# A change to a kernel

A Trainium2 kernel in raw Bass. Each change is traced through the code before it is run; then its result is given, and at the end why.

## The inputs

From the reference program:

~~~python
kernel_name = 'mk_seq_postln_d2_jaxref_r8_d6b08e'
~~~

The reference program's inputs, by name, type and shape:

~~~text
L0_attn_embedding: float32 [4, 1024, 128]
L0_attn_Wq: float32 [128, 128]
L0_attn_bq: float32 [128]
L0_attn_Wk: float32 [128, 128]
L0_attn_bk: float32 [128]
L0_attn_Wv: float32 [128, 128]
L0_attn_bv: float32 [128]
L0_attn_Wo: float32 [128, 128]
L0_attn_bo: float32 [128]
L0_ffn_wqkv: float32 [2, 128, 1536]
L0_ffn_q_scale: float32 [2, 64]
L0_ffn_k_scale: float32 [2, 64]
L0_ffn_wo: float32 [2, 512, 128]
L0_ffn_ln_g: float32 [2, 128]
L0_ffn_ln_b: float32 [2, 128]
L0_ffn_w1: float32 [2, 128, 682]
L0_ffn_b1: float32 [2, 682]
L0_ffn_w2: float32 [2, 341, 128]
L0_ffn_b2: float32 [2, 128]
L1_attn_ln_w: float32 [128]
L1_attn_ln_b: float32 [128]
L1_attn_w_q: float32 [128, 128]
L1_attn_w_kv: float32 [128, 256]
L1_attn_w_o: float32 [128, 128]
L1_attn_theta: float32 []
L1_ffn_w_gate: int32 [384, 128]
L1_ffn_w_up: int32 [384, 128]
L1_ffn_w_down: int32 [128, 384]
~~~

## The kernel

This version passes the check below. Parts that the changes do not touch are left out, as marked.

~~~python
from contextlib import ExitStack
import numpy as np
import concourse.bass as bass
from concourse import mybir
ACT = mybir.ActivationFunctionType
ALU = mybir.AluOpType
AX = mybir.AxisListType
F32 = mybir.dt.float32
BF16 = mybir.dt.bfloat16
I32 = mybir.dt.int32
P = 128
B = 4
S = 1024
# ... lines 14 to 16 left out
CH = 512
CT = CH // P
# ... lines 19 to 24 left out
WH = 8
WD = 64
INNER = WH * WD
WINDOW = 64
KEYS = WINDOW + P
PAIRS = WH // 2
HALF = WH // 2
HIDDEN = 341
# ... lines 33 to 41 left out
    def __init__(self, eng, sem, per, i, passed=None):
        self.eng, self.sem, self.per, self.i, self.n, self.passed = eng, sem, per, i, 0, passed
# ... lines 44 to 53 left out
class Scope:
# ... lines 55 to 57 left out
    def sb(self, name, shape, dt=F32):
        return self.ctx.enter_context(self.nc.sbuf_tensor(f"{self.tag}_{name}", shape, dt))
    def ps(self, name, shape, dt=F32):
        return self.ctx.enter_context(self.nc.psum_tensor(f"{self.tag}_{name}", shape, dt))
    def sem(self, name):
        handle = self.nc.alloc_semaphore(name=f"{self.tag}_{name}")
        if not self.handles:
            self.signals.callback(self.clear)
        self.handles.append(handle)
        return handle
# ... lines 68 to 71 left out
    def sems(self, name, n=2):
        return [self.sem(f"{name}{k}") for k in range(n)]
# ... lines 74 to 76 left out
class Landing:
    def __init__(self, s, name, per):
        self.sems, self.count = s.sems(name), 16 * per
    def all(self, eng):
        for sem in self.sems:
            eng.wait_ge(sem, self.count)
class Kept:
    LOADS = 8 + 2 * (5 + 14) + 5 + 3
    def __init__(self, nc, ctx, early):
        s = Scope(nc, ctx, "kept")
        self.nc = nc
        self.ident_in, self.arrived, self.ready = s.sem("ident_in"), s.sem("arrived"), s.sem("ready")
        self.ident = s.sb("ident", [P, P])
        self.wqkv = s.sb("wqkv", [P, 3 * D])
        self.wo = s.sb("wo", [P, D])
        self.gain, self.bias = s.sb("gain", [P, 1]), s.sb("bias", [P, 1])
        self.raw = s.sb("raw", [P, 3, 3 * P], I32)
        self.cast = s.sb("cast", [P, 3, 3 * P])
        self.angles_in, self.tables_ready, self.trig_ready, self.rope_ready = (
# ... lines 96 to 101 left out
        self.pos = s.sb("pos", [P, S // P])
        self.basef = s.sb("basef", [P, HD // 2])
        self.hi16 = s.sb("hi16", [P, 1], BF16)
        self.ang = s.sb("ang", [P, 4, S // P, HD // 2])
        self.trig = s.sb("trig", [P, 2, S // P, HD // 2])
        self.rt = s.sb("rt", [P, 4, S // P, HD])
        self.rope = s.sb("rope", [P, 2, S])
# ... lines 109 to 116 left out
        self.mixer_in = {"N": s.sb("N", [P, 2, CT, D]), "HT": s.sb("HT", [P, 2, CH]), "mhalf": s.sb("mhalf", [P, CT]),
                         "stats": s.sb("stats", [P, CT, 6]), "mv": s.sb("mv", [P, 2, 2, CT, 2])}
        self.mixer_in.update({n: s.sb(n, [P, 2, 2, CT]) for n in ("veps", "rstd", "shift")})
# ... lines 120 to 123 left out
        self.wo0 = s.sb("wo0", [P, D])
        self.bo0 = s.sb("bo0", [P, D])
        self.local = [{"wqkv": s.sb(f"wqkv{n}", [P, 3 * INNER]), "wo": s.sb(f"lwo{n}", [P, PAIRS, D]),
                       "scales": s.sb(f"scales{n}", [P, 2, WD]), "tab": s.sb(f"tab{n}", [P, 4, S // P, WD])} for n in range(2)]
        self.ffn = [{"wg": s.sb(f"wg{n}", [P, HIDDEN]), "wu": s.sb(f"wu{n}", [P, HIDDEN]), "wd": s.sb(f"wd{n}", [P, 3, D]),
                     "own": s.sb(f"own{n}", [P, 8]), "b2r": s.sb(f"b2r{n}", [P, D])} for n in range(2)]
        self.rows = s.sb("rows", [P, 2, S // P, H, HD])
    def load_ident(self, eng, a):
        eng.dma_start(self.ident[:, :], a["ident"]).then_inc(self.ident_in, 16)
    def load(self, eng, a, share):
        def bring(dst, src):
            eng.dma_start(dst, src).then_inc(self.arrived, 16)
        if share == 0:
            bring(self.wo0[:, :], a["L0_attn_Wo"])
# ... lines 138 to 172 left out
    def prepare_tables(self, pool, layer):
        pool.wait_ge(self.arrived, 16 * self.LOADS)
        nc, half_d, k = self.nc, WD // 2, self.local[layer]
        for z in range(2):
            cos, sin = k["tab"][:, 2 * z, :, :], k["tab"][:, 2 * z + 1, :, :]
            g = k["scales"][:, z, :].rearrange("p (a d) -> p a d", a=1)
            nc.gpsimd.tensor_tensor(cos, cos, g.broadcast_to([P, S // P, WD]), ALU.mult).then_inc(self.ready, 1)
# ... lines 180 to 245 left out
    def spread_rows(self, pool):
        pool.wait_ge(self.rope_ready, 8)
        for z in range(2):
            one = self.rt[:, z].rearrange("p t (a d) -> p t a d", a=1)
            self.nc.gpsimd.tensor_copy(self.rows[:, z], one.broadcast_to([P, S // P, H, HD])).then_inc(self.spread, 1)
# ... lines 251 to 338 left out
        last = nc.vector.bn_stats(stats[:, t, :], x[:, t, :])
# ... lines 340 to 342 left out
        last = nc.vector.bn_aggr(mv[:, t, :], stats[:, t, :])
    st.then_wait(last)
    return nc.vector.tensor_scalar(veps[:, :], mv[:, :, 1], EPS, None, ALU.add)
def phase_l0_project(nc, s, kept, a, x, wq, bq, wk, bk, wv, bv, q_parts, k_parts, v_all, zero_rows, zeros_d, operands):
    CHUNKS = T // CH
    BATCHES = B - 1
    Q, K, V = operands
    SCALE = float(HD) ** -0.5
    with s.ctx:
        ident, bvr = kept.ident, kept.mixer_in["N"][:, 0, 0, :]
        w = {n: s.sb("w" + n, [P, D]) for n in "qkv"}
        bias = {n: s.sb("b" + n, [P, 1]) for n in "qk"}
        bqs = s.sb("bqs", [P, 1])
        X = s.sb("X", [P, 2, CT, D])
        XT = s.sb("XT", [P, 2, CH])
        F = {n: s.sb("f" + n, [P, 2, CH]) for n in "qk"}
        R = s.sb("R", [P, CH])
        PT = {n: s.sb("pt" + n, [P, 2, 3, CH], BF16) for n in "qk"}
        pT = [s.ps(f"pT{j}", [P, CH]) for j in range(2)]
        pM = {n: [s.ps(f"p{n}{j}", [P, CH]) for j in range(2)] for n in "qkv"}
        qk_in, v_in = s.sem("qk_in"), s.sem("v_in")
        zeroed = s.sem("zeroed")
        bias_scaled = s.sem("bias_scaled")
        cleared = s.sem("cleared")
        first_in, batch_in = s.sem("first_in"), s.sem("batch_in")
        x_in = s.sems("x_in")
        x_turned = s.sem("x_turned")
        xt_ready = s.sem("xt_ready")
        made = {n: s.sem("made" + n) for n in "qkv"}
        taken = {n: s.sem("taken" + n) for n in "qkv"}
        split = {n: s.sem("split" + n) for n in "qk"}
        stored = {n: s.sems("stored" + n) for n in "qk"}
        dve_step = s.sem("dve_step")
        with nc.Block() as block:
            RUNS = [(0, 3), (3, 2), (5, 1)]
            def keys_of(eng, b, signal, cols=slice(0, S)):
                for part, (band, n) in enumerate(RUNS):
                    first = GROUP_ROWS * (b // GB) + band * HD
                    of_head = k_parts[part:part + 1, 0:HD, b * S + cols.start:b * S + cols.stop]
# ... lines 382 to 402 left out
            def _(sp):
# ... lines 404 to 439 left out
                sp.wait_ge(batch_in, 16 * (2 * len(RUNS) * B - 2 * len(RUNS)))
                sp.wait_ge(zeroed, 16 * len(zero_rows))
            @block.tensor
            def _(pe):
# ... lines 444 to 450 left out
                def project(c):
                    pe.wait_ge(xt_ready, c + 1)
                    for n in "qk":
                        if c > 1:
                            pe.wait_ge(taken[n], c - 1)
                        nc.tensor.matmul(pM[n][c % 2][:, :], w[n][:, :], XT[:, c % 2, :], start=True, stop=True).then_inc(made[n], 1)
# ... lines 457 to 463 left out
                    last.then_inc(made["v"], 1)
# ... lines 465 to 473 left out
            def _(act):
# ... lines 475 to 478 left out
                def take_turned(c):
                    act.wait_ge(x_turned, c + 1)
                    if c > 1:
                        act.wait_ge(made["v"], c - 1)
                    nc.scalar.copy(XT[:, c % 2, :], pT[c % 2][:, :]).then_inc(xt_ready, 1)
# ... lines 484 to 488 left out
                for c in range(CHUNKS):
                    j = c % 2
                    for n, b, scale in (("q", bqs, SCALE), ("k", bias["k"], 1.0)):
                        act.wait_ge(made[n], c + 1)
# ... lines 493 to 498 left out
                    act.wait_ge(made["v"], c + 1)
# ... lines 500 to 540 left out
class ProjectTail:
# ... lines 542 to 544 left out
    def __init__(self, nc, s, kept, attn, x_in_d, x_out_d, landing, following, pX, pS):
        self.nc, self.kept, self.attn, self.landing, self.following = nc, kept, attn, landing, following
# ... lines 547 to 549 left out
        self.room, self.AT = kept.mixer_in, kept.mixer_in["HT"]
        self.pX, self.pY = pX, [None] * self.HALF + [pS[y // 2][:, y % 2, :] for y in range(4)]
        self.x_in = s.sems("x_in", len(self.ORDER))
        (self.half_set, self.turned, self.at_ready, self.made, self.biased, self.added, self.var_ready, self.rstd_ready,
         self.shift_ready, self.normed, self.stats_step, self.stats_passed) = (
            s.sem(n) for n in "half_set turned at_ready made biased added var_ready rstd_ready shift_ready z_normed stats_step stats_passed".split())
    def banks(self, slot):
        for i in range(self.HALF):
            self.pY[i] = self.pX[slot][:, :]
        return [self.pX[(slot + 1) % 3], self.pX[(slot + 2) % 3]]
# ... lines 560 to 562 left out
    def store(self, sp):
        for i, c in enumerate(self.ORDER):
            if i == 2:
                sp.wait_ge(self.landing.sems[0], 16)
                self.following.load(sp)
            sp.wait_ge(self.normed, i + 1)
            sp.dma_start(self.out_rows[c // 2, c % 2], self.chunks[:, c]).then_inc(self.landing.sems[i % 2], 16)
    def gpsimd(self, pool):
        r = self.room
        nc = self.nc
        nc.gpsimd.memset(r["mhalf"][:, :], -0.5).then_inc(self.half_set, 1)
# ... lines 574 to 578 left out
        for i in range(len(self.ORDER)):
# ... lines 580 to 583 left out
            nc.gpsimd.tensor_tensor(r["rstd"][:, 0, j], r["veps"][:, 0, j], r["mhalf"][:, :], ALU.pow).then_inc(self.rstd_ready, 1)
    def turn(self, pe, i, pT):
        c = self.ORDER[i]
        if i > 1:
            pe.wait_ge(self.at_ready, i - 1)
        for t in range(CT):
            last = self.nc.tensor.transpose(pT[i % 2][:, t * P:(t + 1) * P], self.attn[:, c * CT + t, :], self.kept.ident[:, :])
        last.then_inc(self.turned, 1)
    def project(self, pe, i):
        pe.wait_ge(self.at_ready, i + 1)
# ... lines 594 to 598 left out
        last.then_inc(self.made, 1)
    def take(self, eng, copy, i, pT):
        eng.wait_ge(self.turned, i + 1)
        if i > 1:
            eng.wait_ge(self.made, i - 1)
        copy(self.AT[:, i % 2, :], pT[i % 2][:, :]).then_inc(self.at_ready, 1)
# ... lines 605 to 618 left out
    def add(self, dve, i):
        r, j, x = self.room, i % 2, self.chunks[:, self.ORDER[i]]
        dve.wait_ge(self.made, i + 1)
        dve.wait_ge(self.biased, i + 1)
        self.nc.vector.tensor_tensor(x, self.pY[i].rearrange("p (t d) -> p t d", t=CT), x, ALU.add).then_inc(self.added, 1)
# ... lines 624 to 687 left out
def phase_l0_heads(nc, s, ended, kept, a, q_parts, k_parts, v_all, attn, operands, x_out_d, landing, following):
    UNITS = 2 * H
    NT = S // P
    HQ = S // 2
# ... lines 692 to 694 left out
    RING = 3
# ... lines 696 to 701 left out
    with s.ctx:
        ident = kept.ident
        Q, K, V = operands
        E = [s.sb(f"E{j}", [P, B, HQ]) for j in range(SLOTS)]
# ... lines 706 to 709 left out
        negp = [s.sb(f"negp{j}", [MAX_ROWS * ROWS, P], BF16) for j in range(2)]
        O = s.sb("O", [P, HQ])
        OS = s.sb("OS", [P, HQ])
        inv = s.sb("inv", [P, QT, B])
        last_inv = s.sb("last_inv", [P, QT, B])
        ones = s.sb("ones", [P, 1])
        minus = s.sb("minus", [P, 1])
        pS = [s.ps(f"pS{j}", [P, 2, HQ]) for j in range(2)]
        pX = [s.ps(f"pX{j}", [P, S // 2]) for j in range(RING)]
        pO = s.ps("pO", [P, HQ])
        loaded = s.sems("loaded", R)
        v_ready = s.sems("v_ready", R)
        scored = s.sems("scored")
        exped = s.sems("exped")
        summed = s.sems("summed", SLOTS)
        crossed = s.sem("crossed")
        topped = s.sem("topped")
        folded = s.sems("folded")
        neg_turned = s.sems("neg_turned")
        neg_high = s.sem("neg_high")
        neg_parted = s.sems("neg_parted")
        constants = s.sem("constants")
        neg_split = s.sems("neg_split")
        neg_stored = s.sems("neg_stored")
# ... lines 734 to 752 left out
        class Banks:
            def __init__(self):
                self.at, self.last = 0, ["top"] * RING
            def take(self, kind="top"):
                slot, held = self.at % RING, self.last[-RING]
                back = RING - 1 - sum(k != "top" for k in self.last[len(self.last) - RING:])
                self.at += 1
                self.last.append(kind)
                return slot, held, back
# ... lines 762 to 767 left out
        with nc.Block() as block:
# ... lines 769 to 878 left out
            def _(pe):
                banks = Banks()
                turned = [None, None]
                def bank(kind, tops):
                    slot, held, back = banks.take(kind)
                    if held == "neg":
                        pe.wait_ge(neg_split[turned[0].z], turned[0].h + 1)
                    elif held == "out":
                        pe.wait_ge(o_taken, turned[1].n + 1)
# ... lines 888 to 977 left out
                pT = tail.banks(banks.at % RING)
# ... lines 979 to 988 left out
            def _(act):
                banks = Banks()
# ... lines 991 to 996 left out
                def take_neg(m):
# ... lines 998 to 1001 left out
                    nc.scalar.copy(negp[m.z][:, :], pX[slot][0:MAX_ROWS * ROWS, 0:P]).then_inc(neg_split[m.z], 1)
                def take_out(n):
# ... lines 1004 to 1006 left out
                    nc.scalar.copy(OS[:, :], pX[slot][:, :]).then_inc(o_taken, 1)
# ... lines 1008 to 1010 left out
                def unit(n, before, after, after2):
                    for g in range(NT):
                        act.wait_ge(summed[g % SLOTS], (NT // SLOTS) * n.n + g // SLOTS)
                        for k in range(2):
                            act.wait_ge(scored[k], NT * n.n + g + 1)
                            nc.scalar.activation(E[g % SLOTS][:, 2 * k:2 * k + 2, :], pS[k][:, :, :], ACT.Exp).then_inc(exped[k], 1)
# ... lines 1017 to 1032 left out
                pT = tail.banks(banks.at % RING)
# ... lines 1034 to 1036 left out
            def _(dve):
                banks = Banks()
                def top(m, q):
                    if q == 0:
                        dve.wait_ge(folded[m.z], m.h)
                    for k in range(2):
                        slot, _, _ = banks.take()
                        dve.wait_ge(crossed, TOPS * m.n + 2 * q + k + 1)
                        nc.vector.tensor_reduce(top2[m.z][:, ROW_ORDER[q], k:k + 1], pX[slot][:, :], AX.X, ALU.max).then_inc(topped, 1)
# ... lines 1046 to 1084 left out
class LocalStart:
    def __init__(self, nc, s, kept, x_pad):
        self.nc, self.kept, self.x_pad = nc, kept, x_pad
        tiles = kept.rows[:, :, :, :, :].rearrange("p z t h d -> p z t (h d)")
        self.Hs, self.HT, self.Y = tiles[:, 0, 0:4, :], tiles[:, 1, 0:3, :], tiles[:, 1, 4:6, :]
        self.h_in = s.sems("h_in", 4)
        self.turned, self.ht_ready = s.sem("turned"), s.sem("ht_ready")
# ... lines 1092 to 1096 left out
    def turn(self, pe, bank):
        pe.wait_ge(self.h_in[0], 32)
        self.nc.tensor.transpose(bank[:, 0:P], self.Hs[:, 0, :], self.kept.ident[:, :]).then_inc(self.turned, 1)
    def take(self, act, bank):
        act.wait_ge(self.turned, 1)
        self.nc.scalar.copy(self.HT[:, 0, :], bank[:, 0:P]).then_inc(self.ht_ready, 1)
# ... lines 1103 to 1108 left out
class FfnFeed:
    def __init__(self, nc, room, s, mids, first_rows, weights):
        self.nc, self.mids, self.first_rows, self.weights = nc, mids, first_rows, weights
        self.room = {n: room.sb(n, shape) for n, shape in (
            ("H", [P, 2, CT, D]), ("X0", [P, 2, CT, D]), ("X1", [P, 2, CT, D]), ("HT", [P, 2, CH]), ("mhalf", [P, CT]),
            ("stats", [P, CT, 6]), ("mv", [P, 2, 2, CT, 2]), ("veps", [P, 2, 2, CT]), ("rstd", [P, 2, 2, CT]))}
        self.h_in, self.x_in = s.sems("h_in_f"), s.sems("x_in_f")
        self.mhalf_set, self.in_step, self.stats_passed = s.sem("mhalf_set_f"), s.sem("in_step"), s.sem("stats_passed")
        self.var_in, self.rstd_in, self.h_normed, self.turned, self.ht_ready = (
            s.sem(n) for n in ("var_in", "rstd_in", "h_normed", "turned_f", "ht_ready_f"))
    CHUNKS = T // CH
# ... lines 1120 to 1128 left out
    def load_h(self, sp, n):
        layer, nn = n // self.CHUNKS, n % self.CHUNKS
        if n >= 2:
            sp.wait_ge(self.turned, n - 1)
# ... lines 1133 to 1136 left out
    def load_x(self, sp, n):
        layer, nn = n // self.CHUNKS, n % self.CHUNKS
        for r, x in enumerate(self.residuals(layer)):
            sp.dma_start(self.room[f"X{r}"][:, n % 2], self.rows(x, nn)).then_inc(self.x_in[n % 2], 16)
    def halves(self, pool):
        self.nc.gpsimd.memset(self.room["mhalf"][:, :], -0.5).then_inc(self.mhalf_set, 1)
        pool.wait_ge(self.mhalf_set, 1)
    def power(self, pool, n):
        r = self.room
        pool.wait_ge(self.var_in, n + 1)
        self.nc.gpsimd.tensor_tensor(r["rstd"][:, 0, n % 2], r["veps"][:, 0, n % 2], r["mhalf"][:, :], ALU.pow).then_inc(self.rstd_in, 1)
# ... lines 1148 to 1171 left out
def phase_layers(nc, tensors, signals, kept, start, arrived, feed, pad, into_mixer, ended):
    NT = S // P
    RING = 4
    LAYERS = 2
    ALL = LAYERS * TILES
    CHUNKS = T // CH
    KT = -(-HIDDEN // P)
# ... lines 1179 to 1181 left out
    mhalf = s.sb("mhalf", [P, 2 * WH])
    X = s.sb("X", [P, 2, D])
    Hs, HT, Y = start.Hs, start.HT, start.Y
# ... lines 1185 to 1188 left out
    C = s.sb("C", [P, 2, 2, INNER])
    N = s.sb("N", [P, 2, 2, INNER])
    V = s.sb("V", [P, 2, INNER])
    VA = s.sb("VA", [P, 2, INNER])
    QT = s.sb("QT", [P, PAIRS, P])
    KTT = s.sb("KT", [P, PAIRS, 2, 2, WINDOW])
    nb = s.sb("nb", [P, 2, WH])
    tot, rec = (s.sb(n, [P, WH]) for n in ("tot", "rec"))
    E = s.sb("E", [P, 2, PAIRS, P])
    ET = s.sb("ET", [P, 2, PAIRS, P])
    OT = s.sb("OT", [P, PAIRS, P])
    G = [s.sb(f"G{k}", [P, CH]) for k in range(KT)]
    U = [s.sb(f"U{k}", [P, 2, CH]) for k in range(KT)]
    FY = s.sb("FY", [P, 2, CT, D])
    stats = s.sb("stats", [P, CT, 6])
    mv = s.sb("mv", [P, 2, CT, 2])
    veps, rstd, shift = (s.sb(n, [P, 2, CT]) for n in ("veps", "rstd", "shift"))
    pS = [s.ps(f"pS{u}", [P, 2, PAIRS, P]) for u in range(2)]
    pQK = s.ps("pQK", [P, 2, INNER])
    pV = s.ps("pV", [P, INNER])
    pO = s.ps("pO", [P, PAIRS, P])
    banks = [[pS[u][:, z, :, :].rearrange("p a c -> p (a c)") for z in range(2)] for u in range(2)] + [[pQK[:, z, :] for z in range(2)]]
    pY = pO[:, :, :].rearrange("p a c -> p (a c)")
    token_rows = kept.token_rows[:, :, :].rearrange("p (c t) d -> p c t d", t=CT)
    s = signals
    mhalf_set = s.sem("mhalf_set")
    cleared, least_set = s.sem("cleared"), s.sem("least_set")
    h_in, turned, ht_ready = start.h_in, start.turned, start.ht_ready
    x_in, stored = s.sems("x_in"), s.sems("stored")
    v_low, v_high = s.sems("v_low"), s.sems("v_high")
    (qk_made, v_made, v_ready, squared, summed, clamped, inv_ready, spun,
     added, rotated, qk_turned, q_ready, k_ready, scored, biased, weighed, ot_ready, y_made, y_ready) = (
        s.sem(n) for n in "qk_made v_made v_ready squared summed clamped inv_ready spun "
        "added rotated qk_turned q_ready k_ready scored biased weighed ot_ready y_made y_ready".split())
    exped, inverted, scaled, e_turned, et_ready = (s.sems(n) for n in "exped inverted scaled e_turned et_ready".split())
    made, gated, hid_ready = (s.sem(n) for n in ("made", "gated", "hid_ready"))
    down_made, down_taken, var_out, rstd_out, shift_out, done = (
        s.sem(n) for n in ("down_made", "down_taken", "var_out", "rstd_out", "shift_out", "done"))
    out_step, out_passed, x_summed = (s.sem(n) for n in ("out_step", "out_passed", "x_summed"))
    x_stored = s.sems("x_stored")
# ... lines 1229 to 1238 left out
    class Chunk:
# ... lines 1240 to 1244 left out
        def pair(self, k):
# ... lines 1246 to 1258 left out
        before = [(m, j) for m in range(n, -1, -1) for j in range(KT - 1, -1, -1) if (m, j) < (n, k) and CHUNK[m].pair(j) == p]
# ... lines 1260 to 1263 left out
    def run(layer, n, *ops):
        for op, offset, *rest in ops:
            if 0 <= n + offset < TILES:
                op(Tile(TILES * layer + n + offset), *rest)
# ... lines 1268 to 1271 left out
    with nc.Block() as block:
        @block.sync
        def _(sp):
# ... lines 1275 to 1305 left out
            def store_x(n):
                sp.wait_ge(down_taken, n + 1)
                sp.dma_start(feed.rows(pad["l0"][:, 1:1 + S, :], n), token_rows[:, n]).then_inc(x_stored[n % 2], 16)
# ... lines 1309 to 1349 left out
        def _(pe):
            def turn(t):
                if t.k == 0:
                    return
                pe.wait_ge(h_in[t.ring], 32 * (t.per(RING) + 1))
                reach(pe, ht_ready, t.k)
                if t.kk == 0:
                    n, k = [(m, j) for m in range(CHUNKS) for j in range(KT) if CHUNK[m].pair(j) == 2][-1]
                    pe.wait_ge(hid_ready, KT * n + k + 1)
                    dst = pQK[:, 0, 0:P]
                elif t.kk < 3:
                    if t.layer:
                        pe.wait_ge(feed.ht_ready, CHUNKS * t.layer)
# ... lines 1363 to 1368 left out
                nc.tensor.transpose(dst, Hs[:, t.ring, :], ident[:, :]).then_inc(turned, 1)
            def qk(t):
                pe.wait_ge(ht_ready, t.k + 1)
# ... lines 1372 to 1375 left out
            def v(t):
                reach(pe, v_ready, t.k)
                if t.kk == 0:
                    pe.wait_ge(ht_ready, t.k + 3)
                nc.tensor.matmul(pV[:, :], HT[:, t.turn, :], t.wqkv[:, 2 * INNER:3 * INNER], start=True, stop=True).then_inc(v_made, 1)
# ... lines 1381 to 1458 left out
                nc.tensor.matmul(banks[p][0][0:rows, :], m.wg[:, k * P:k * P + rows], feed.room["HT"][:, m.u, :], start=True, stop=True)
                nc.tensor.matmul(banks[p][1][0:rows, :], m.wu[:, k * P:k * P + rows], feed.room["HT"][:, m.u, :], start=True, stop=True)\
# ... lines 1461 to 1636 left out
        def _(pool):
# ... lines 1638 to 1652 left out
            def root(t):
                pool.wait_ge(clamped, t.k + 1)
                reach(pool, rotated, t.k)
                nc.gpsimd.tensor_tensor(inv[:, :], ss[:, :], mhalf[:, :], ALU.pow).then_inc(inv_ready, 1)
# ... lines 1657 to 1663 left out
            def power_out(n):
# ... lines 1665 to 1667 left out
                nc.gpsimd.tensor_tensor(rstd[:, m.u], veps[:, m.u], feed.room["mhalf"][:, :], ALU.pow).then_inc(rstd_out, 1)
# ... lines 1669 to 1696 left out
        def _(dve):
# ... lines 1698 to 1719 left out
            def take_v(t):
# ... lines 1721 to 1724 left out
                nc.vector.tensor_copy(V[:, t.u, :], pV[:, :]).then_inc(v_ready, 1)
# ... lines 1726 to 1739 left out
            def add_x(t):
# ... lines 1741 to 1743 left out
                nc.vector.tensor_tensor(Y[:, t.u, :], pO[:, 0, :], X[:, t.u, :], ALU.add).then_inc(y_ready, 1)
            def feed_take(n):
                m = CHUNK[n]
                dve.wait_ge(feed.turned, n + 1)
                reach(dve, made, KT * (n - 1))
                nc.vector.tensor_scalar(feed.room["HT"][:, m.u, :], m.turned_in(), m.own[:, 2 * KT:2 * KT + 1], m.own[:, 2 * KT + 1:2 * KT + 2],
                                        ALU.mult, ALU.add).then_inc(feed.ht_ready, 1)
            def hidden(n, k):
                m, rows = CHUNK[n], width[k]
                dve.wait_ge(gated, KT * n + k + 1)
                reach(dve, down_made, n - 1)
                nc.vector.scalar_tensor_tensor(U[k][0:rows, m.u, :], banks[m.pair(k)][1][0:rows, :], m.own[0:rows, KT + k:KT + k + 1],
                                               G[k][0:rows, :], ALU.add, ALU.mult).then_inc(hid_ready, 1)
            def add_rows(n):
# ... lines 1758 to 1763 left out
                nc.vector.tensor_tensor(dst, pY.rearrange("p (t d) -> p t d", t=CT), feed.room["X0"][:, m.u], ALU.add).then_inc(down_taken, 1)
# ... lines 1765 to 1806 left out
            def forward(layer):
# ... lines 1808 to 1838 left out
                if following:
                    run(layer + 1, -1, (spin, 2, 0))
# ... lines 1841 to 1844 left out
                if following:
                    run(layer + 1, -1, (spin, 2, 1), (sum_squares, 2), (take_v, 1), (clamp, 2))
# ... lines 1847 to 1852 left out
                forward(layer)
class IntStart:
    def __init__(self, nc, s, sems, kept, hidden):
        self.nc, self.kept, self.hidden, self.KT = nc, kept, hidden, hidden // P
# ... lines 1857 to 1872 stand in the diff
        if n > 0:
            pe.wait_ge(self.ht_ready, n)
        for t in range(CT):
            last = self.nc.tensor.transpose(bank[:, t * P:(t + 1) * P], self.rows[:, n, t, :], ident[:, :])
        last.then_inc(self.turned, 1)
    def take(self, dve, bank, n=0):
        dve.wait_ge(self.turned, n + 1)
        self.nc.vector.tensor_copy(self.room["HT"][:, n % 2, :], bank).then_inc(self.ht_ready, 1)
def phase_ffn(nc, s, start, ended, kept, weights, c, gate, hidden, ln, norm_out, by_act, x_out_d=None, arrived=None, landing=None, following=None):
    KT = -(-hidden // P)
    width = [min(P, hidden - k * P) for k in range(KT)]
    CHUNKS = T // CH
    with s.ctx:
        ident = kept.ident
        wg, wu, wd = (weights[n] for n in ("wg", "wu", "wd"))
        own = start.own if ln else None
        HT = start.room["HT"]
        token_rows = kept.token_rows[:, :, :].rearrange("p (c t) d -> p c t d", t=CT)
        G = [s.sb(f"G{k}", [P, CH]) for k in range(KT)]
        U = [s.sb(f"U{k}", [P, 2, CH]) for k in range(KT)]
        Y = s.sb("Y", [P, 2, CT, D])
        halves = s.sb("halves", [P, CT])
        stats = s.sb("stats", [P, CT, 6])
        mv = s.sb("mv", [P, 2, CT, 2])
        veps, rstd, shift = (s.sb(n, [P, 2, CT]) for n in ("veps", "rstd", "shift"))
        pT = s.ps("pT", [P, CH])
        pG = [s.ps(f"pG{k}", [P, CH]) for k in range(KT)]
# ... lines 1900 to 1906 stand in the diff
        stored = landing.sems if landing else None
        y_free = y_taken if norm_out else done
        TERMS = []
        if ln:
            TERMS = [lambda u, r=r: start.room[f"X{r}"][:, u] for r in range(1, len(start.residuals))]
            TERMS.append(lambda u: start.b2r[:, :].rearrange("p (t d) -> p t d", t=1).broadcast_to([P, CT, D]))
        def residual(n):
            return start.room["X0"][:, n % 2] if ln else token_rows[:, n]
        with nc.Block() as block:
# ... lines 1916 to 1946 left out
            def _(pool):
                nc.gpsimd.memset(halves[:, :], -0.5).then_inc(halves_set, 1)
                pool.wait_ge(halves_set, 1)
                def step(n):
# ... lines 1951 to 1957 left out
                    if ln and live(n):
                        pool.wait_ge(start.x_in[u], 16 * len(start.residuals) * (n // 2 + 1))
                        for a, term in enumerate(TERMS):
# ... lines 1961 to 1969 left out
            def _(pe):
                if not ln:
                    pe.wait_ge(start.weights_ready, 3)
                def step(n):
                    u = n % 2
# ... lines 1975 to 1980 stand in the diff
                        nc.tensor.matmul(pU[k][0:m, :], wu[:, k * P:k * P + m], HT[:, u, :], start=True, stop=True)\
                            .then_inc(made[k], 1)
                    if live(n):
                        pe.wait_ge(ht_ready, n + 1)
                        for k in range(KT - 1):
                            up(k)
                    if live(n - 1):
                        for k in range(KT):
                            reach(pe, hid_ready[k], n)
                        reach(pe, y_free, n - 1)
                        for t in range(CT):
                            for k in range(KT):
                                m = width[k]
                                last = nc.tensor.matmul(pY[:, t * P:(t + 1) * P], U[k][0:m, 1 - u, t * P:(t + 1) * P], wd[0:m, k, :],
                                                        start=(k == 0), stop=(k == KT - 1))
# ... lines 1996 to 2003 left out
            def _(act):
                def gate_of(n, k):
                    act.wait_ge(made[k], n + 1)
# ... lines 2007 to 2009 left out
                    nc.scalar.activation(G[k][0:m, :], pG[k][0:m, :], gate, bias=bias, scale=c).then_inc(gated[k], 1)
# ... lines 2011 to 2031 left out
            def _(dve):
                def step(n):
                    u, o, v = n % 2, n - 1, 1 - n % 2
                    def hidden_features(k):
                        m = width[k]
                        dve.wait_ge(gated[k], n + 1)
                        reach(dve, y_made, n - 1)
                        nc.vector.scalar_tensor_tensor(U[k][0:m, u, :], pU[k][0:m, :], own[0:m, KT + k:KT + k + 1] if ln else c,
                                                       G[k][0:m, :], ALU.add if ln else ALU.mult, ALU.mult).then_inc(hid_ready[k], 1)
# ... lines 2041 to 2080 left out
class MixerStart:
    def __init__(self, nc, s, kept):
        self.nc, self.kept, self.room = nc, kept, kept.mixer_in
        self.rows = kept.token_rows[:, :, :].rearrange("p (c t) d -> p c t d", t=CT)
        self.halves_set, self.in_step, self.stats_passed = s.sem("halves_set"), s.sem("in_step"), s.sem("stats_passed")
        self.var_in, self.rstd_in, self.shift_in, self.h_normed, self.turned, self.ht_ready = (
            s.sem(n) for n in ("var_in", "rstd_in", "shift_in", "h_normed", "turned", "ht_ready"))
    def power(self, pool, c):
        r = self.room
        if c == 0:
            self.nc.gpsimd.memset(r["mhalf"][:, :], -0.5).then_inc(self.halves_set, 1)
# ... lines 2092 to 2095 left out
        self.nc.gpsimd.tensor_tensor(r["rstd"][:, 0, c % 2], r["veps"][:, 0, c % 2], r["mhalf"][:, :], ALU.pow).then_inc(self.rstd_in, 1)
# ... lines 2097 to 2109 left out
    def norm(self, act, c):
        r, u = self.room, c % 2
        if c > 1:
            act.wait_ge(self.turned, c - 1)
# ... lines 2114 to 2118 left out
    def turn(self, pe, bank, c=0):
        pe.wait_ge(self.h_normed, c + 1)
        if c > 0:
            pe.wait_ge(self.ht_ready, c)
        for t in range(CT):
            last = self.nc.tensor.transpose(bank[:, t * P:(t + 1) * P], self.room["N"][:, c % 2, t, :], self.kept.ident[:, :])
        last.then_inc(self.turned, 1)
    def take(self, act, bank, c=0):
        act.wait_ge(self.turned, c + 1)
        self.nc.scalar.activation(self.room["HT"][:, c % 2, :], bank[:, :], ACT.Identity, bias=self.kept.bias[:, :], scale=self.kept.gain[:, :])            .then_inc(self.ht_ready, 1)
# ... lines 2129 to 2140 left out
def phase_l1_attention(nc, s, kept, start, following, ended):
# ... lines 2142 to 2145 left out
    CHUNKS = 2 * B
    UP = [0, 4, 2, 6, 1, 5, 3, 7]
    with s.ctx:
        ident, wqkv, wo = kept.ident, kept.wqkv, kept.wo
        X, room = start.rows, start.room
        HT, mhalf, stats, mv, veps, rstd, shift = (room[n] for n in ("HT", "mhalf", "stats", "mv", "veps", "rstd", "shift"))
# ... lines 2152 to 2157 left out
        ZC = s.sb("ZC", [P, 2 * P])
        Z2 = s.sb("Z2", [P, PH, VW])
        OT = s.sb("OT", [P, 2, CH])
        rec = s.sb("rec", [P, 2, CT, PH])
        A = s.sb("A", [P, 2, CT, D])
        AT = s.sb("AT", [P, 2, CH])
        Y = s.sb("Y", [P, 2, CT, D])
        pT = s.ps("pT", [P, CH])
        pM = [s.ps(f"pM{z}", [P, CH]) for z in range(2)]
        pK, pV = s.ps("pK", [P, CH]), s.ps("pV", [P, CH])
        pF = [s.ps(f"pF{z}", [P, CH]) for z in range(2)]
        pZ = s.ps("pZ", [P, CH])
        set_up = s.sem("set_up")
        ht_ready = start.ht_ready
        q_made, q_spun, q_ready, formed, ft_ready = (s.sem(n) for n in ("q_made", "q_spun", "q_ready", "formed", "ft_ready"))
        kv_made, v_taken, k_spun, k_added, fk_ready = (s.sem(n) for n in ("kv_made", "v_taken", "k_spun", "k_added", "fk_ready"))
        z_made, zt_ready, z_turned, zc_ready, z_mixed, z_ready = (
            s.sem(n) for n in ("z_made", "zt_ready", "z_turned", "zc_ready", "z_mixed", "z_ready"))
        o_made, o_turned, rec_ready, a_ready, a_turned, at_ready, y_made, y_taken = (
            s.sem(n) for n in ("o_made", "o_turned", "rec_ready", "a_ready", "a_turned", "at_ready", "y_made", "y_taken"))
        ot_ready = s.sems("ot_ready")
# ... lines 2179 to 2187 left out
        def run(b, *ops):
            for op, j, offset, *rest in ops:
                if 0 <= b + offset < B:
                    op(Chunk(b + offset, j), *rest)
        with nc.Block() as block:
            @block.gpsimd
            def _(pool):
# ... lines 2195 to 2204 left out
                def power_out(m):
                    reach(pool, done, m.c - 1)
                    pool.wait_ge(var_out, m.c + 1)
                    nc.gpsimd.tensor_tensor(rstd[:, 1, m.u], veps[:, 1, m.u], mhalf[:, :], ALU.pow).then_inc(rstd_out, 1)
# ... lines 2209 to 2240 left out
            def _(pe):
# ... lines 2242 to 2245 left out
                def make_q(m):
                    pe.wait_ge(ht_ready, m.c + 1)
# ... lines 2248 to 2253 left out
                def make_kv(m):
                    pe.wait_ge(ht_ready, m.c + 1)
# ... lines 2256 to 2262 left out
                def form(m, n):
# ... lines 2264 to 2268 left out
                    nc.tensor.matmul(pF[n % 2][:, :], kept.forms[rows, quarter % 2, par, :], QR[rows, m.u, :], start=True, stop=True).then_inc(formed, 1)
# ... lines 2270 to 2289 left out
                def mix_z(m):
                    pe.wait_ge(zc_ready, m.b + 1)
                    nc.tensor.matmul(pZ[:, 0:2 * P], kept.mixer[:, :], ZC[:, :], start=True, stop=True).then_inc(z_mixed, 1)
# ... lines 2293 to 2316 left out
                def project(m):
                    pe.wait_ge(at_ready, m.c + 1)
                    for t in range(CT):
                        last = nc.tensor.matmul(pT[:, t * P:(t + 1) * P], AT[:, m.u, t * P:(t + 1) * P], wo[:, :], start=True, stop=True)
                    last.then_inc(y_made, 1)
                def step(b):
                    run(b, (turn_h, 0, 1), (make_q, 0, 1), (make_kv, 0, 1), (turn_h, 1, 1), (read_out, 0, 0, 0), (form, 0, 1, 0),
# ... lines 2324 to 2329 left out
                for b in range(-1, B):
                    step(b)
                pe.wait_ge(ft_ready, PH * CHUNKS)
                pe.wait_ge(k_spun, CHUNKS)
                following.turn_weights(pe, (pF[0], pF[1], pK))
# ... lines 2335 to 2340 stand in the diff
                    start.norm(act, m.c)
                def norm_out(m):
                    act.wait_ge(shift_out, m.c + 1)
                    for t in range(CT):
                        last = nc.scalar.activation(X[:, m.c, t, :], Y[:, m.u, t, :], ACT.Identity, bias=shift[:, 1, m.u, t:t + 1],
                                                    scale=rstd[:, 1, m.u, t:t + 1])
                    last.then_inc(done, 1)
                def take_h(m):
                    reach(act, kv_made, m.c - 1)
                    reach(act, q_made, m.c - 1)
                    if m.c > 0:
                        start.take(act, pT, m.c)
                def take_v(m):
# ... lines 2354 to 2358 left out
                    nc.scalar.copy(v, pV[:, :].rearrange("p (n r d) -> p n r d", r=2, d=HD)).then_inc(v_taken, 1)
                def take_form(m, n):
# ... lines 2361 to 2363 left out
                    nc.scalar.activation(FT[:, m.u, UP[n], :], pF[n % 2][:, :], ACT.Square, bias=kept.mixed[:, 20:21]).then_inc(ft_ready, 1)
                def take_z(m):
                    act.wait_ge(z_made, 2 * (m.b + 1))
                    reach(act, z_turned, m.b)
                    nc.scalar.copy(ZT[:, :, 0:2 * FORMS], pZ[:, 0:4 * FORMS].rearrange("p (g f) -> p g f", g=2)).then_inc(zt_ready, 1)
                def take_zt(m):
                    act.wait_ge(z_turned, m.b + 1)
                    reach(act, z_mixed, m.b)
                    nc.scalar.copy(ZC[:, :], pZ[:, 2 * P:4 * P]).then_inc(zc_ready, 1)
                def take_out(m, g):
                    act.wait_ge(o_made, 2 * m.c + g + 1)
                    reach(act, o_turned, 2 * (m.c - 1) + g + 1)
                    nc.scalar.copy(OT[:, g, :], pM[0][:, :]).then_inc(ot_ready[g], 1)
                def take_a(m):
                    act.wait_ge(a_turned, m.c + 1)
                    reach(act, y_made, m.c - 1)
                    nc.scalar.copy(AT[:, m.u, :], pT[:, :]).then_inc(at_ready, 1)
                def step(b):
                    run(b, (take_h, 0, 1), (take_out, 0, 0, 0), (take_v, 0, 1), (take_h, 1, 1), (take_out, 0, 0, 1), (take_form, 0, 1, 0),
                        (take_form, 0, 1, 1), (take_form, 0, 1, 2), (take_form, 0, 1, 3), (take_form, 0, 1, 4), (take_form, 0, 1, 5),
# ... lines 2384 to 2390 stand in the diff
            def _(dve):
                def stats_in(m):
                    start.take_stats(dve, m.c)
                def stats_out(m):
# ... lines 2395 to 2399 left out
                def spin_q(m):
# ... lines 2401 to 2403 left out
                    nc.vector.tensor_tensor(CQ[:, m.u], pM[0][:, :], kept.rope[:, 0, cols], ALU.mult)
                    nc.vector.tensor_tensor(SQ[:, m.u], pM[1][:, :], kept.rope[:, 1, cols], ALU.mult).then_inc(q_spun, 1)
# ... lines 2406 to 2416 left out
                def take_mixed(m):
# ... lines 2418 to 2425 left out
                def divide(m, g):
# ... lines 2427 to 2436 left out
                def add_x(m):
                    dve.wait_ge(y_made, m.c + 1)
                    reach(dve, done, m.c - 1)
                    nc.vector.tensor_tensor(Y[:, m.u], pT[:, :].rearrange("p (t d) -> p t d", t=CT), X[:, m.c], ALU.add).then_inc(y_taken, 1)
                def shift_in_by(m):
                    start.shift_by(dve, m.c)
                def shift_out_by(m):
                    dve.wait_ge(rstd_out, m.c + 1)
                    reach(dve, done, m.c - 1)
                    nc.vector.scalar_tensor_tensor(shift[:, 1, m.u], mv[:, 1, m.u, :, 0], -1.0, rstd[:, 1, m.u], ALU.mult, ALU.mult)\
                        .then_inc(shift_out, 1)
# ... lines 2448 to 2459 stand in the diff
    q_parts = scratch("q_parts", [3, P, T], BF16)
    k_parts = scratch("k_parts", [3, P, T], BF16)
    pad = {n: scratch(n, [B, 1 + S, D]) for n in ("xa", "m0", "l0", "m1")}
    tokens = {n: v[:, 1:1 + S, :] for n, v in pad.items()}
    with ExitStack() as ctx:
        early = ctx.enter_context(ExitStack())
        kept = Kept(nc, ctx, early)
# ... lines 2467 to 2486 left out
        with ExitStack() as rooms:
            room = Scope(nc, rooms, "w")
# ... lines 2489 to 2541 left out
~~~

## The check

Each version is built for the chip and then run in the instruction-level simulator with its race detector on. The run must end, and the outputs must be finite and agree with the reference within bounds. A version can fail by a data race, a semaphore race, a deadlock, NaN or inf, wrong values, a read of memory that it has not written, or a refusal by the build. The simulator fills memory that was never written with NaN and refuses most reads of bytes that still belong to an earlier tile.

## Change 1, to the kernel above

~~~diff
--- before.py
+++ after.py
@@ -1857,16 +1857,27 @@
         self.weights = {"wg": s.sb("wg", [P, hidden]), "wu": s.sb("wu", [P, hidden]), "wd": s.sb("wd", [P, self.KT, D])}
         self.room = {"HT": s.sb("HT", [P, 2, CH])}
         self.rows = kept.token_rows[:, :, :].rearrange("p (c t) d -> p c t d", t=CT)
-        self.weights_turned, self.weights_ready, self.turned, self.ht_ready = (
-            sems.sem(n) for n in ("weights_turned", "weights_ready", "turned", "ht_ready"))
+        self.weights_turned, self.weights_ready, self.turned, self.ht_ready, self.made, self.silu_set = (
+            sems.sem(n) for n in ("weights_turned", "weights_ready", "turned", "ht_ready", "made_first", "silu_set"))
+        self.silu = s.sb("silu", [P, CT])
+    def load_silu(self, act):
+        self.nc.scalar.activation(self.silu[:, :], self.kept.mixer_in["mhalf"][:, :], ACT.Silu).then_inc(self.silu_set, 1)
+    def first_products(self, pe, banks):
+        pe.wait_ge(self.ht_ready, 1)
+        for z, w in enumerate((self.weights["wg"], self.weights["wu"])):
+            pe.wait_ge(self.weights_ready, z + 1)
+            last = self.nc.tensor.matmul(banks[z][:, :], w[:, 0:P], self.room["HT"][:, 0, :], start=True, stop=True)
+        last.then_inc(self.made, 1)
     def turn_weights(self, pe, banks):
         for z in range(3):
             for t in range(self.KT):
                 last = self.nc.tensor.transpose(banks[z][:, t * P:(t + 1) * P], self.kept.cast[:, z, t * P:(t + 1) * P], self.kept.ident[:, :])
             last.then_inc(self.weights_turned, 1)
-    def take_weights(self, dve, banks):
+    def take_weights(self, dve, banks, which):
         w = self.weights
         for z, dst in enumerate((w["wg"][:, :], w["wu"][:, :], w["wd"][:, :, :].rearrange("p t d -> p (t d)"))):
+            if z not in which:
+                continue
             dve.wait_ge(self.weights_turned, z + 1)
             self.nc.vector.tensor_copy(dst, banks[z][:, 0:self.hidden]).then_inc(self.weights_ready, 1)
     def turn(self, pe, bank, ident, n=0):
@@ -1900,7 +1911,8 @@
         pU = [s.ps(f"pU{k}", [P, CH]) for k in range(KT)]
         pY = s.ps("pY", [P, CH])
         turned, ht_ready = start.turned, start.ht_ready
-        made, gated, hid_ready = (s.sems(n, KT) for n in ("made", "gated", "hid_ready"))
+        made = [start.made, *s.sems("made", KT - 1)]
+        gated, hid_ready = (s.sems(n, KT) for n in ("gated", "hid_ready"))
         y_made, y_taken, var_out, rstd_out, shift_out, done = (
             s.sem(n) for n in ("y_made", "y_taken", "var_out", "rstd_out", "shift_out", "done"))
         out_step, out_passed, x_summed, halves_set = (s.sem(n) for n in ("out_step", "out_passed", "x_summed", "halves_set"))
@@ -1975,6 +1987,8 @@
                     if live(n + 1):
                         start.turn(pe, pT, ident, n + 1)
                     def up(k):
+                        if n == 0 and k == 0:
+                            return
                         reach(pe, hid_ready[k], n)
                         m = width[k]
                         nc.tensor.matmul(pG[k][0:m, :], wg[:, k * P:k * P + m], HT[:, u, :], start=True, stop=True)
@@ -2335,6 +2349,8 @@
                 pe.wait_ge(v_taken, CHUNKS)
                 pe.wait_ge(done, 1)
                 following.turn(pe, pV, ident)
+                pe.wait_ge(at_ready, CHUNKS)
+                following.first_products(pe, (pM[0], pV))
             @block.scalar
             def _(act):
                 def norm_in(m):
@@ -2384,7 +2400,10 @@
                         (take_out, 1, 0, 0), (take_form, 0, 1, 6), (take_form, 0, 1, 7), (take_a, 0, 0), (take_form, 1, 1, 0),
                         (take_form, 1, 1, 1), (take_out, 1, 0, 1), (take_form, 1, 1, 2), (take_form, 1, 1, 3), (norm_in, 0, 2),
                         (take_form, 1, 1, 4), (take_v, 1, 1), (take_a, 1, 0), (norm_in, 1, 2), (take_form, 1, 1, 5),
-                        (take_form, 1, 1, 6), (norm_out, 0, 0), (take_z, 0, 1), (take_form, 1, 1, 7), (take_zt, 0, 1), (norm_out, 1, 0))
+                        (take_form, 1, 1, 6), (norm_out, 0, 0), (take_z, 0, 1), (take_form, 1, 1, 7), (take_zt, 0, 1))
+                    if b + 1 == B:
+                        following.load_silu(act)
+                    run(b, (norm_out, 1, 0))
                 for b in range(-1, B):
                     step(b)
             @block.vector
@@ -2448,12 +2467,14 @@
                 def step(b):
                     run(b, (stats_in, 0, 2), (spin_q, 0, 1), (spin_k, 0, 1), (stats_in, 1, 2), (divide, 0, 0, 0), (divide, 0, 0, 1),
                         (shift_in_by, 0, 2), (spin_q, 1, 1), (spin_k, 1, 1), (divide, 1, 0, 0), (add_x, 0, 0), (shift_in_by, 1, 2),
-                        (divide, 1, 0, 1), (stats_out, 0, 0), (add_x, 1, 0), (shift_out_by, 0, 0), (stats_out, 1, 0),
-                        (shift_out_by, 1, 0), (take_mixed, 0, 1))
+                        (divide, 1, 0, 1), (stats_out, 0, 0), (add_x, 1, 0), (shift_out_by, 0, 0), (stats_out, 1, 0))
+                    if b + 1 == B:
+                        following.take(dve, pV[:, :])
+                        following.take_weights(dve, (pF[0], pF[1], pK), range(1))
+                    run(b, (shift_out_by, 1, 0), (take_mixed, 0, 1))
                 for b in range(-1, B):
                     step(b)
-                following.take_weights(dve, (pF[0], pF[1], pK))
-                following.take(dve, pV[:, :])
+                following.take_weights(dve, (pF[0], pF[1], pK), range(1, 3))
 def build(nc, a, out):
     def scratch(name, shape, dt=F32):
         return nc.dram_tensor(name, shape, dt, kind="Internal").ap()
~~~

### Trace

1. The hunks, in order.
 - `IntStart.__init__` adds semaphores `made` ("made_first") and `silu_set`, and an SBUF tile `silu` of [P, CT].
 - `load_silu` is a ScalarE activation from `kept.mixer_in["mhalf"]` to `silu`.
 - `first_products` is two matmuls into `banks[0]` and `banks[1]`.
 - `take_weights` gains `which`.
 - `phase_ffn` takes `made[0]` from `start.made`, and `up(0)` at n = 0 returns at once.
 - In `phase_l1_attention`, PE waits `at_ready` for CHUNKS and calls `first_products(pe, (pM[0], pV))`. ScalarE runs `load_silu` before the last `norm_out`. VectorE moves `following.take` and the first weight copy before the last `shift_out_by`.

2. `silu` and `load_silu`. The tile is CT × 4 = 16 bytes per partition. Does the activation read a written `mhalf`? Pool writes it with `memset(r["mhalf"][:, :], -0.5)`. ScalarE's preceding `norm_out(0, 0)` at b = 3 is chunk 6 and waits `shift_out` 7; VectorE's shift follows `rstd_out`, incremented by pool's pow that reads `mhalf[:, :]`. The chain from that pow to ScalarE is printed; lines 2092 to 2095, between the memset and the first pow, are left out. The input and output are both SBUF [128, 4] F32, which ScalarE may access. Nobody reads `silu` or waits on `silu_set`, so that hunk feeds no result.

3. `take_weights`. `range(1)` copies z = 0 after `weights_turned` 1, giving `weights_ready` 1. `range(1, 3)` copies z = 1 and z = 2 after 2 and 3, giving 2 and 3. All increments come from VectorE in that order, so count 1 means wg, 2 means wu and 3 means wd, exactly what `pe.wait_ge(self.weights_ready, z + 1)` assumes.

4. Does the VectorE move close a cycle? At b = 3, VectorE has finished `divide(1, 0, 1)`, `add_x(1, 0)` and `stats_out(1, 0)` before `following.take` waits `turned` 1. PE must finish its last step, see `ft_ready` PH × 8 and `k_spun` 8, then `v_taken` 8 and `done` 1.
 - `ft_ready`, `k_spun` and `v_taken` come from operations with offset 1, which at b = 3 are out of range, so they were issued by b = 2.
 - `done` 1 is chunk 0's `norm_out`, long past.
 - PE's last `project` needs `at_ready` 8 from `take_a(1, 0)`, which depends on divides already issued.
 - ScalarE's `norm_out(0, 0)` needs `shift_out` 7, issued before the new wait.
 
 The delayed `shift_out_by` for chunk 7 feeds only the last `norm_out`, on which none of these PE waits depends. PE's `weights_ready` 2 then follows that shift, whose `rstd_out` 8 comes from pool after `var_out` 8. No cycle appears.

5. Is `pM[0]` still being read when the first product lands? `spin_q` read it for the queries, and `nc.scalar.copy(OT[:, g, :], pM[0][:, :])` is the later reader. The at_ready chain runs from that copy through the output's transpose, the divide, `a_turned` and `take_a`. The middle waits (lines 2293 to 2316 and 2427 to 2436) are left out, but `take_out(1, 0, 1)` also precedes `take_a(1, 0)` on ScalarE's strict FIFO, and PE waits `at_ready` 8. No overtaking is visible.

6. Is `pV` free? `following.turn` writes it, and `copy(self.room["HT"][:, n % 2, :], bank)` reads it and increments `ht_ready`. `first_products` starts with `pe.wait_ge(self.ht_ready, 1)`, which closes both the HT read and the overwrite. The weight transposes lie in `pF[0]`, `pF[1]` and `pK`, other banks.

7. Operands: lhsT is wg[:, 0:128], rhs HT[:, 0, :] of 512 columns, out [128, 512] F32, one 2 KiB bank. start and stop are both set, so each product overwrites, as in `up(0)`, whose width is 128. `start.made` reaches 1 in this phase and 2 at n = 1 of the next; ScalarE's `act.wait_ge(made[k], n + 1)` asks 1 and then 2. The skipped `up(0)` drops only `reach(pe, hid_ready[0], 0)`, a wait for zero; the `ht_ready` wait stays. The count is right.

8. Where does the next phase find the products? `cast` has 3 × P columns per matrix, so KT = 3. The attention phase allocates pT 0, pM 1 and 2, pK 3, pV 4, pF 5 and 6, pZ 7. The feed-forward phase allocates pT 0, pG 1 to 3, pU 4 to 6, pY 7. If both start at bank 0, `pG[0]` has `pM[0]`'s address and `pU[0]` has `pV`'s. The physical data would be right.

9. Who writes `pG[0]` and `pU[0]` under those names before their first read? At n = 0 ScalarE reads `pG[k][0:m, :]` with k = 0, and VectorE reads `pU[0]` as an input of `scalar_tensor_tensor`. The only printed writer of either name is `up(0)`, and it now returns when `n == 0 and k == 0`. The last writes were through `pM[0]` and `pV`, tensors of the previous phase's allocation. The check refuses most reads of bytes that still belong to an earlier tile. `made[0]` orders the accesses in time but does not make the new tensors own the bytes.

10. Does the passing code hand data over this way? The printed handovers keep the handle alive: `kept.mixer_in`, `kept.rows` viewed in `LocalStart`, `pX` and `pS` passed to `ProjectTail`, and HT in `start.room`. None of them reads one PSUM tensor's data through another allocation. This one is new. Left-out lines 2489 to 2541 show neither a shared handle nor its absence, but `pG` and `pU` are printed as fresh `s.ps` allocations.

11. Weighing. Timing, counts and bank addresses hold in the printed lines, and no schedule for a race or deadlock was found. The one exposed access is the n = 0 read of `pG[0]` by ScalarE. It is met on every schedule, since the aliasing does not depend on timing. By address it would deliver the right numbers, so the forecast turns on the ownership rule of the check. Taken as stated, the likeliest result is a refusal of that read in the feed-forward phase.

Verdict before the run: it reads memory that it has not written, or goes out of bounds (chance of passing: 45 in 100).

### Result

The version read memory that it had not written, or went out of bounds.

~~~text
RuntimeError: Attempt to read data for psum tensor f2_pG0 (id: 29) accessed memory that's potentially conflicting with
  - la_pM0 (line 61, 
~~~

## Trying a fix

Step 9 found this fault. f2_pG0, id 29 in the message's first line, is the `pG[0]` that ScalarE reads at n = 0; la_pM0 is the attention phase's `pM[0]`, which holds the product. The second line is cut after 61. `pU[0]` and `pV` share the slip.

~~~diff
--- before.py
+++ after.py
@@ -1861,4 +1861,7 @@
             sems.sem(n) for n in ("weights_turned", "weights_ready", "turned", "ht_ready", "made_first", "silu_set"))
         self.silu = s.sb("silu", [P, CT])
+        self.space = s
+    def open_banks(self):
+        self.banks = [self.space.ps(f"first{z}", [P, CH]) for z in range(2)]
     def load_silu(self, act):
         self.nc.scalar.activation(self.silu[:, :], self.kept.mixer_in["mhalf"][:, :], ACT.Silu).then_inc(self.silu_set, 1)
@@ -1908,6 +1911,6 @@
         veps, rstd, shift = (s.sb(n, [P, 2, CT]) for n in ("veps", "rstd", "shift"))
         pT = s.ps("pT", [P, CH])
-        pG = [s.ps(f"pG{k}", [P, CH]) for k in range(KT)]
-        pU = [s.ps(f"pU{k}", [P, CH]) for k in range(KT)]
+        pG = [start.banks[0], *[s.ps(f"pG{k}", [P, CH]) for k in range(1, KT)]]
+        pU = [start.banks[1], *[s.ps(f"pU{k}", [P, CH]) for k in range(1, KT)]]
         pY = s.ps("pY", [P, CH])
         turned, ht_ready = start.turned, start.ht_ready
@@ -2160,4 +2163,5 @@
     CHUNKS = 2 * B
     UP = [0, 4, 2, 6, 1, 5, 3, 7]
+    following.open_banks()
     with s.ctx:
         ident, wqkv, wo = kept.ident, kept.wqkv, kept.wo
@@ -2178,6 +2182,6 @@
         Y = s.sb("Y", [P, 2, CT, D])
         pT = s.ps("pT", [P, CH])
-        pM = [s.ps(f"pM{z}", [P, CH]) for z in range(2)]
-        pK, pV = s.ps("pK", [P, CH]), s.ps("pV", [P, CH])
+        pM = [following.banks[0], s.ps("pM1", [P, CH])]
+        pK, pV = s.ps("pK", [P, CH]), following.banks[1]
         pF = [s.ps(f"pF{z}", [P, CH]) for z in range(2)]
         pZ = s.ps("pZ", [P, CH])
~~~

Both products now stay in tensors that live from the attention phase into the feed-forward phase, so the n = 0 reads use the handles that PE wrote. Each phase still takes 8 banks, 2 of them shared. The banks open only at the attention phase, after the earlier phases that fill PSUM. The left-out lifetime of the scope given to `IntStart` is the main risk; a hidden race in the early products is the other. Chance of passing: 83 in 100.

The patched version passed the check.

The run confirms that both first products pass the check through the shared handles, and that no second fault lay behind the refused read; the patched version was not run on a chip. The patch cures the fault and keeps the early products. It changes only the allocation: the instructions and waits of change 1 stay, but writer and reader now share a bank by the code's own handles and not by a match in allocation order. It gives up two banks to the scope of `IntStart` until that scope closes, and where it closes is not printed. The handles could also be passed on as arguments, as `pX` and `pS` are to `ProjectTail`, but they would still have to be opened in a scope that outlasts both phases; that form was not run.

## Why change 1 failed

The deciding rule is the check's: most reads of bytes that still belong to an earlier tile are refused. Before the change, `up(0)` protected these lines: at n = 0 it wrote `pG[0]` and `pU[0]` under the names by which they were then read.

The Trainium skill's PSUM page says that the `has_written` bits belong to physical PSUM, so tensors that alias a bank share them. The products lie in those physical bytes too, so with matching addresses a chip would likely read the right ones. Only the checker is known to object; no chip run was made.

The trace in hindsight. The verdict named the right kind of failure, although it left 45 in 100 for a pass. Step 9 decided it. The message confirms step 8's overlap of `pG[0]` with `pM[0]`; the overlap of `pU[0]` with `pV` stays inferred from printed allocation order. It also settles step 10's doubt about lines 2489 to 2541: no shared handle saved the read.

One statement is false: step 11 calls ScalarE's n = 0 read of `pG[0]` "the one exposed access", although step 9 had already named VectorE's read of `pU[0]`, which is exposed in the same way.

Step 2 leaned on unprinted lines 2092 to 2095, step 5 on 2293 to 2316 and 2427 to 2436. Step 7 took `reach(pe, hid_ready[0], 0)` as "a wait for zero" although the body of `reach` is not printed. The patched version keeps the moved waits of step 4 and the early products of steps 5 and 6, and it passed, so the check found no deadlock or race in them.

To carry over. When a change moves the write of a PSUM or SBUF result into an earlier phase, check that writer and reader use the same allocation: a matching address and a semaphore do not make a fresh tensor's bytes its own for this checker.
